# A change to a kernel

A Trainium2 kernel in raw Bass. Each change is traced through the code before it is run; then its result is given, and at the end why.

## The inputs

From the reference program:

~~~python
kernel_name = 'mk_macaron_d1_jaxref_r8_c119d0'
~~~

The reference program's inputs, by name, type and shape:

~~~text
L0_attn_hidden_states: float32 [4, 512, 256]
L0_attn_wq_a: float32 [256, 64]
L0_attn_q_a_norm_w: float32 [64]
L0_attn_wq_b: float32 [64, 2048]
L0_attn_wkv_a: float32 [256, 128]
L0_attn_kv_a_norm_w: float32 [64]
L0_attn_wkv_b: float32 [64, 2048]
L0_attn_wo: float32 [1024, 256]
L0_ffn_gate_kernel: float32 [256, 8]
L0_ffn_w0_kernel: float32 [8, 256, 512]
L0_ffn_w1_kernel: float32 [8, 256, 512]
L0_ffn_wo_kernel: float32 [8, 512, 256]
~~~

## The kernel

This version passes the check below. Parts that the changes do not touch are left out, as marked.

~~~python
import math
from contextlib import ExitStack
import numpy as np
import concourse.bass as bass
from concourse import mybir
F32 = mybir.dt.float32
F32R = mybir.dt.float32r
I32 = mybir.dt.int32
U32 = mybir.dt.uint32
ALU = mybir.AluOpType
ACT = mybir.ActivationFunctionType
AX = mybir.AxisListType
P = 128
B, S, D = 4, 512, 256
T = B * S
NT = T // P
GT = S // P
NG = NT // GT
KC = D // P
GN = (GT, 2)
E, TOPK, MLP = 8, 2, 512
MC = MLP // P
REGION = T + P
TILES = (T * TOPK + E * (P - 1)) // P
# ... lines 25 to 30 stand in the diff
HALF = ROPE // 2
PAIRS = NH // 2
SCALE = (HD + ROPE) ** -0.5
NPAIR = B * PAIRS
LN_EPS, RMS_EPS = 1e-5, 1e-6
F32_SHARED = 13 * S + P
PT_WORDS = 10 * GT * P
F32R_SHARED = 8 * S + PT_WORDS + B * GT * HD + 4 * 3 * P
BY_ACT, BY_DVE = (2, 3, 6), (0, 1, 4, 5, 7)
AHEAD = 3
def rope_tables():
    base, factor, fast, slow, orig, mscale = 10000.0, 40.0, 32.0, 1.0, 512, 0.707
# ... lines 43 to 53 left out
C_ID, C_UP, C_ONE = 0, P, 2 * P
# ... lines 55 to 63 left out
C_ALL = C_SIN + S
def constants():
    c = np.zeros((P, C_ALL), np.float32)
    c[:, C_ID:C_ID + P] = np.eye(P)
    c[:, C_UP:C_UP + P] = np.triu(np.ones((P, P)), 1)
    c[:, C_ONE:C_ONE + P] = 1.0
    c[:, C_IOTA:C_IOTA + E] = np.arange(E)
    c[:, C_BASE:C_BASE + E] = np.arange(E) * REGION
# ... lines 72 to 77 left out
    c[:, C_COS:C_SIN] = np.tile(cos.T, (4, 1))
    c[:, C_SIN:C_ALL] = np.tile(sin.T, (4, 1))
# ... lines 80 to 84 left out
    def step(self, ins):
        ins.then_inc(self.sem, 1)
        self.done += 1
    def settle(self):
        self.eng.wait_ge(self.sem, self.done)
def build(nc, x_in, wq_a, qn_w, wq_b, wkv_a, kvn_w, wkv_b, wo, gate, w0, w1, wout, const, ids_in, out):
    xs = nc.dram_tensor("rows_by_expert", [E * REGION + SPARE * P, ROW], F32, kind="Internal").ap()
    xd = nc.dram_tensor("x_after_moe", [T, D], F32, kind="Internal").ap()
    invd = nc.dram_tensor("inverse_sums", [NPAIR, 2 * S], F32, kind="Internal").ap()
    atd = nc.dram_tensor("attended_transposed", [B * PAIRS * P, S], F32, kind="Internal").ap()
    ctx = ExitStack()
    with ctx:
        def sb(name, shape, dt=F32):
            return ctx.enter_context(nc.sbuf_tensor(name, shape, dt))
# ... lines 99 to 102 left out
        bank = [ctx.enter_context(nc.psum_tensor(f"bank{k}", [P, 512], F32)) for k in range(8)]
        wraw = sb("expert_weights", [P, 2, WEXP])
        whi = sb("expert_weights_high", [P, 2 * WEXP], F32R)
        wlo_at = -(-nc.sbuf_base // 32) * 32
        wlo = sb("expert_weights_low", [P, 2 * WEXP], F32R)
        wlo_plain = nc.alloc_sbuf_tensor_at("expert_weights_low_plain", [P, 2 * WEXP], F32, offset=wlo_at)
        parts = sb("split_rows_and_inner", [P, 2 * (3 * D + MLP)], F32R)
        cst = sb("constants", [P, C_ALL])
        ids = sb("token_ids", [P, NT], I32)
        gate_sb = sb("gate_weights", [P, KC, E])
        wproj = sb("attention_in_weights", [P, KC, 3 * HD])
        norm_w = sb("latent_norm_weights", [P, 2])
        rows = [sb(f"rows{u}", [P, GT, TOPK, ROW]) for u in range(2)]
        wpair = sb("query_weights", [P, PAIRS, 3, P])
        rows.append(wpair[:, :, :, :].rearrange("p a s n -> p (a s n)")[:, 0:GT * TOPK * ROW]
# ... lines 118 to 123 stand in the diff
        split = nc.alloc_sbuf_tensor_at("shared_split", [P, F32R_SHARED], F32R, offset=shared_at + 4 * F32_SHARED)
        used = [0]
        def tiny(shape, dt=F32):
            n = int(np.prod(shape))
            v = small[:, used[0]:used[0] + n]
            used[0] += n
            assert used[0] <= 1160
            if dt != F32:
                v = v.bitcast(dt)
            names = "abcd"[:len(shape)]
            return v.rearrange(f"p ({' '.join(names)}) -> p {' '.join(names)}", **dict(zip(names, shape)))
        def area(at, shape, parts=P):
            n = int(np.prod(shape))
            v = shared[0:parts, at:at + n]
            names = "abcd"[:len(shape)]
            return v.rearrange(f"p ({' '.join(names)}) -> p {' '.join(names)}", **dict(zip(names, shape)))
        def split_area(t, at, shape):
# ... lines 141 to 147 stand in the diff
        kcos = cst[:, C_KCOS:C_KSIN].rearrange("p (t c) -> p t c", t=GT)
        ksin = cst[:, C_KSIN:C_COS].rearrange("p (t c) -> p t c", t=GT)
        qcos, qsin = cst[:, C_COS:C_SIN], cst[:, C_SIN:C_ALL]
        stats = tiny([GT, 6])
        mv = tiny([NT, 2])
        veps = tiny([NT])
        rstd = tiny([NT])
        logit = tiny([GT, E])
        top = tiny([GT, 8])
        topi = tiny([GT, 8], U32)
        topf = tiny([GT, TOPK])
        diff = tiny([GT])
        e2 = tiny([GT])
# ... lines 161 to 170 stand in the diff
        cnt = tiny([E])
        over = tiny([E, NT])
        ntile = tiny([E])
        tend = tiny([E])
        zero8 = tiny([E])
        cnt_i = tiny([E], I32)
        texp = tiny([TILES])
        tfirst = tiny([TILES])
        trow = tiny([TILES])
        row_tab = tiny([TILES], I32)
        exp_tab = tiny([TILES], I32)
# ... lines 182 to 192 left out
        xall = area(0, [NT, D])
        o = NT * D
        stage_q = area(o, [NH * 2 * HD])
        stage_kv = area(o + 2048, [NH * 2 * HD], HD)
        stage_o = area(o + 4096, [NH, D], HD)
# ... lines 198 to 200 left out
        o = 2 * GT * D
        ge_tab = area(o, [TILES, E])
        o = 2 * GT * D
        xslot = [area(o + k * ROW, [ROW]) for k in range(3)]
        o += 3 * ROW + 2
        gated = area(o, [MLP])
        inter = area(o + MLP, [MLP])
        ysb = [area(o + 2 * MLP + k * D, [D]) for k in range(3)]
# ... lines 209 to 223 left out
        xTh, xTl = (split_area(parts, k * 3 * D, [3, KC, P]) for k in range(2))
        interTh, interTl = (split_area(parts, 6 * D + k * MLP, [MC, P]) for k in range(2))
        late = wraw[:, :, :].rearrange("p a n -> p (a n)")
        xprep = [late[:, u * GT * D:(u + 1) * GT * D].rearrange("p (a n) -> p a n", a=GT) for u in range(2)]
        m = 2 * GT * D
# ... lines 229 to 237 left out
        x2group = [wlo_plain[:, 2 * B * S + k * GT * D:2 * B * S + (k + 1) * GT * D].rearrange("p (a n) -> p a n", a=GT)
                   for k in range(2)]
        xTr = [wvo[:, 0:KC * S // D, :].rearrange("p a n -> p (a n)").rearrange("p (c n) -> p c n", c=KC),
# ... lines 241 to 253 left out
        carry_ready, counts_psum, tables_ready, tails_zeroed = sems("carry_ready", 2), sems("counts_psum", 2), sems("tables_ready", 2), sems("tails_zeroed", 2)
# ... lines 255 to 309 left out
        def _(sp):
            sp.dma_start(cst[:, :], const).then_inc(const_in, 16)
# ... lines 312 to 322 left out
            sp.dma_start(stage_kv, wkv_b).then_inc(attw_in, 16)
            sp.dma_start(stage_o, wo.rearrange("(h v) n -> v h n", v=HD)).then_inc(attw_in, 16)
            def load_expert(f, e):
                to = wraw[:, bass.ds(e % 2, 1), :].rearrange("p a n -> p (a n)")
                for at, w, chunks, n in ((0, w0, KC, MLP), (KC * MLP, w1, KC, MLP), (2 * KC * MLP, wout, MC, D)):
                    sp.dma_start(to[:, at:at + chunks * n].rearrange("p (c n) -> p c n", c=chunks),
                                 w[bass.ds(e, 1)].rearrange("a (c p) n -> p (a c) n", p=P)).then_inc(w_in[f], 16)
            load_expert(0, 0)
            load_expert(0, 1)
            sp.dma_start(xd, x_in.rearrange("b s d -> (b s) d")).then_inc(xd_copied, 16)
            sp.wait_ge(zrow_ready, 2)
            for k in range(SPARE):
# ... lines 335 to 345 stand in the diff
                def load_rows(t, v, again):
                    at = sp.value_load(row_tab[0:1, bass.ds(t, 1)], min_val=0, max_val=E * REGION + (SPARE - 1) * P)
                    if again:
                        sp.wait_ge(tag_sb[f], t - 2)
                    sp.dma_start(xslot[v], xs[bass.ds(at, P), :]).then_inc(slots_in[f][v], 16)
                load_rows(0, 0, False)
                load_rows(1, 1, False)
                sp.wait_ge(wlo_ready[f], 2)
                sp.wait_ge(outer_low_ready[f], 1)
                sp.wait_ge(w_in[f], 2 * 48)
                load_expert(f, 2)
                def step(i, k):
                    t = i * 3 + k
                    if not isinstance(i, int) or t < TILES - 2:
                        load_rows(t + 2, (k + 2) % 3, not isinstance(i, int) or t > 0)
                    if is_first(i, k):
                        return
                    e = sp.value_load(load_tab[0:1, bass.ds(t, 1)], min_val=0, max_val=E - 2)
                    with sp.If(e > 0):
                        sp.wait_ge(wlo_ready[f], e * 2)
                        sp.wait_ge(outer_low_ready[f], e)
                        sp.wait_ge(w_in[f], e * 48 + 48)
                        load_expert(f, e + 1)
                expert_steps(sp, step)
                for v in range(3):
                    sp.wait_ge(added[f][v], 16 * TILES // 3)
            moe(0)
            def load_prep(g):
                if g > 1:
# ... lines 375 to 380 stand in the diff
            def spread(p, par):
                sp.wait_ge(invT_sb, p + 1)
                sp.dma_start(invd[p:p + 1, :].rearrange("a (k q) -> (a k) q", k=8), invT).then_inc(inv_stored, 16)
                sp.wait_ge(inv_stored, (p + 1) * 16)
                for hh in range(2):
                    sp.dma_start(inv[par][hh * HD:(hh + 1) * HD], invd[p:p + 1, hh * S:(hh + 1) * S].to_broadcast([HD, S])).then_inc(inv_in[par], 16)
            first = xd[0:S, :].rearrange("(t p) d -> p t d", p=P)
            for k in range(2):
                sp.dma_start(xprep[0][:, 2 * k:2 * k + 2, :], first[:, 2 * k:2 * k + 2, :]).then_inc(x_in_sem[2 * k], 16)
            for g in range(1, 3):
                load_prep(g)
            spread(0, 0)
            spread(1, 1)
            load_prep(3)
# ... lines 395 to 400 stand in the diff
                    sp.wait_ge(xn_ready[2], (g - 1) * GT // GN[1])
                sp.dma_start(x2group[g % 2], xd[g * S:(g + 1) * S, :]
                             .rearrange("(t p) d -> p t d", p=P)).then_inc(x_in_sem[g % 2], 16)
            def load_attended(g):
                if g > 1:
                    sp.wait_ge(wo_psum, (g - 1) * GT)
                for v in range(2):
                    sp.wait_ge(att_stored[v], 16 * (g + 1) * PAIRS // 2)
                sp.dma_start(attl[g % 2], atd[g * PAIRS * P:(g + 1) * PAIRS * P, :]
                             .rearrange("(a p) s -> p a s", p=P)).then_inc(attl_in[g % 2], 16)
            load_x(0)
            load_attended(0)
            load_x(1)
# ... lines 414 to 423 stand in the diff
                if g + 2 < NG:
                    load_attended(g + 2)
                    load_x(g + 2)
                elif g + 2 == NG:
                    sp.wait_ge(wo_psum, (g + 1) * GT)
                    load_expert(1, 0)
                    load_expert(1, 1)
            for u in range(2):
                sp.wait_ge(out_stored[u], 16 * NG // 2)
            moe(1)
        @block.gpsimd
        def _(pool):
            nc.gpsimd.memset(zrow[:, 0:D + 1], 0.0).then_inc(zrow_ready, 1)
            nc.gpsimd.memset(zrow[:, D + 1:ROW].bitcast(I32), SKIP).then_inc(zrow_ready, 1)
            def root(n, at, count):
                nc.gpsimd.tensor_tensor(rstd[:, bass.ds(at, count)], veps[:, bass.ds(at, count)],
                                        minus_half[:, 0:count], ALU.pow).then_inc(rstd_ready[n], 1)
            def scatter(f, g, ks=range(TOPK)):
# ... lines 442 to 444 left out
                for k in ks:
                    for j in range(GN[f]):
                        nc.gpsimd.indirect_dma_start(
                            out=xs, out_offset=bass.IndirectOffsetOnAxis(ap=slot[u][:, k, j:j + 1], axis=0),
                            in_=rows[u][:, j, k, :], in_offset=None).then_inc(scattered[f][u], 16)
            def add_results(f, dst):
                def outer_low(e):
                    par = e % 2
                    pool.wait_ge(whi_ready[f], e * 3 + 3)
                    nc.gpsimd.tensor_tensor(wlo[:, bass.ds(par * WEXP + 2 * WPIECE, WPIECE)],
                                            wraw[:, bass.ds(par, 1), 2 * WPIECE:3 * WPIECE].rearrange("p a n -> p (a n)"),
                                            whi[:, bass.ds(par * WEXP + 2 * WPIECE, WPIECE)].bitcast(F32),
                                            ALU.subtract).then_inc(outer_low_ready[f], 1)
                pool.wait_ge(tables_ready[f], 2)
                for t in range(TILES):
                    v = t % 3
                    if t + 1 < TILES:
                        e = pool.value_load(split_tab[0:1, t + 1:t + 2], min_val=0, max_val=E - 1)
# ... lines 463 to 466 left out
                    nc.gpsimd.indirect_dma_start(
                        out=dst, out_offset=bass.IndirectOffsetOnAxis(ap=tag[:, t, 1:2].bitcast(U32), axis=0),
                        in_=ysb[v], in_offset=None, bounds_check=T - 1, oob_is_err=False,
                        compute_op=ALU.add).then_inc(added[f][v], 16)
# ... lines 471 to 489 left out
            def rope_sum(p):
# ... lines 491 to 493 left out
                nc.gpsimd.tensor_tensor(rope, ropeA, ropeB, ALU.add).then_inc(rope_ready, 1)
# ... lines 495 to 503 left out
            def multiply(p, par):
# ... lines 505 to 508 left out
                nc.gpsimd.tensor_tensor(att[par], raw[par], inv[par], ALU.mult).then_inc(att_ready, 1)
# ... lines 510 to 521 left out
            def norm_tiles(g):
                pool.wait_ge(rstd_ready[1], g + 2)
                for j in range(GT):
                    x = xprep[g % 2][:, j, :]
                    ins = G.tensor_scalar(x, x, mv[:, j:j + 1, 0:1].rearrange("p a b -> p (a b)"),
                                          rstd[:, j:j + 1], ALU.subtract, ALU.mult)
                ins.then_inc(xn_ready[1], 1)
            def turn_keys(g):
                pool.wait_ge(proj_sb, g * 2 + 2)
                for n, (x, table) in enumerate(((HD, kcos), (HD + 1, ksin), (HD + 1, kcos), (HD, ksin))):
                    own.step(G.tensor_tensor(rt[n], proj[:, :, x:2 * HD:2], table, ALU.mult))
            def scale_keys(g):
                own.settle()
                pool.wait_ge(k_low, g * 3)
                for at in (0, 2 * HD):
                    G.tensor_tensor(keys[:, :, at:at + HALF], rt[0], rt[1], ALU.subtract)
                    G.tensor_tensor(keys[:, :, at + HALF:at + HD], rt[2], rt[3], ALU.add)
                pool.wait_ge(rms_ready, g + 1)
                for k in range(2):
                    G.tensor_tensor(cqn[:, :, k * HD:(k + 1) * HD], proj[:, :, 2 * HD:3 * HD],
                                    rrms[:, :, 1:2].to_broadcast([P, GT, HD]), ALU.mult)
                G.tensor_tensor(keys[:, :, HD:2 * HD], proj[:, :, 0:HD],
                                rrms[:, :, 0:1].to_broadcast([P, GT, HD]), ALU.mult).then_inc(keys_ready, 1)
# ... lines 545 to 559 left out
            def pair(p, par):
# ... lines 561 to 565 left out
                if p + 3 < NPAIR:
                    load_weights(p + 3, 1 - par)
                if p + 1 < NPAIR:
# ... lines 569 to 572 left out
                if b < B and j == 3:
                    root_latents(b)
                    turn_keys(b)
                if b < B and j == 4:
                    scale_keys(b)
                    keep_values(b)
                if p + 2 < NPAIR:
                    rope_sum(p + 2)
            for p in range(NPAIR):
                pair(p, p % 2)
            multiply(NPAIR - 2, 0)
            multiply(NPAIR - 1, 1)
# ... lines 585 to 590 stand in the diff
                    pool.wait_ge(veps_ready[2], g + 3)
                    root(2, 0, GN[1])
                scatter(1, g, (1,))
            for u in range(2):
                pool.wait_ge(out_stored[u], 16 * NG // 2)
            add_results(1, out.rearrange("b s d -> (b s) d"))
        @block.scalar
        def _(act):
            own = Steps(act, own_a)
            def copy_rows(f, g):
                act.wait_ge(xn_ready[2 * f], g + 1)
                to = rows[g % 3][:, 0:GN[f], :, :]
                nc.scalar.copy(to[:, :, 1, 0:D], to[:, :, 0, 0:D]).then_inc(xn_copied[f], 1)
# ... lines 604 to 637 left out
            def split_high(f, e, piece):
                par = e % 2
                nc.scalar.copy(whi[:, bass.ds(par * WEXP + piece * WPIECE, WPIECE)],
                               wraw[:, bass.ds(par, 1), piece * WPIECE:(piece + 1) * WPIECE]
# ... lines 642 to 654 left out
            def moe(f):
                def xt_high(t, v):
                    act.wait_ge(xt_psum[f], t + 1)
                    nc.scalar.copy(xTh[:, v, :, :].rearrange("p c n -> p (c n)"), bank[0][:, 0:D]).then_inc(xth_sb[f], 1)
# ... lines 659 to 661 left out
                def step(i, k):
                    t = i * 3 + k
                    if is_first(i, k):
                        xt_high(0, 0)
                    else:
                        e = act.value_load(split_tab[0:1, bass.ds(t, 1)], min_val=0, max_val=E - 1)
                        it_high(t - 1)
                    act.wait_ge(h0_psum[f], t + 1)
                    nc.scalar.activation(gated, bank[4][:, :], ACT.Silu).then_inc(silu_ready[f], 1)
                    if not is_last(i, k):
                        xt_high(t + 1, (k + 1) % 3)
                    if not is_first(i, k):
                        with act.If(e > 0):
                            act.wait_ge(w_in[f], e * 48 + 48)
                            split_high(f, e, 0)
                            split_high(f, e, 1)
                            act.wait_ge(y_psum[f], t)
                            split_high(f, e, 2)
                act.wait_ge(tables_ready[f], 2)
# ... lines 681 to 731 left out
            def pair(p, par):
                first, last = p == 0, p == NPAIR - 1
# ... lines 734 to 771 left out
            for p in range(NPAIR):
                pair(p, p % 2)
            take_inverse(NPAIR - 1)
# ... lines 775 to 789 left out
        def _(dve):
            own = Steps(dve, own_v)
            V = nc.vector
            def ln_stats(x, at, tiles, signal):
# ... lines 794 to 796 left out
                for j in range(tiles):
                    own.step(V.bn_aggr(mv[:, bass.ds(at + j, 1), :].rearrange("p a b -> p (a b)"), stats[:, j, :]))
                own.settle()
                ins = V.tensor_scalar(veps[:, bass.ds(at, tiles)],
                                      mv[:, bass.ds(at, tiles), 1:2].rearrange("p a b -> p (a b)"),
                                      LN_EPS, None, ALU.add)
# ... lines 803 to 806 left out
            def ln_rows(n, x, at, g, u):
                for j in range(GN[n // 2]):
                    ins = V.tensor_scalar(rows[u][:, j, 0, 0:D], x[:, j, :],
                                          mv[:, bass.ds(at + j, 1), 0:1].rearrange("p a b -> p (a b)"),
                                          rstd[:, bass.ds(at + j, 1)], ALU.subtract, ALU.mult)
# ... lines 812 to 819 left out
            def choose(f, g):
# ... lines 821 to 832 left out
                V.tensor_tensor(diff[:, 0:n].unsqueeze(2), top[:, 0:n, 1:2], top[:, 0:n, 0:1], ALU.subtract).then_inc(diff_ready[f], 1)
                own.settle()
                iota_b = iota_e.unsqueeze(1).to_broadcast([P, n, E])
                own.step(V.tensor_tensor(hot1[:, 0:n], iota_b, topf[:, 0:n, 0:1].to_broadcast([P, n, E]), ALU.is_equal))
                own.step(V.tensor_tensor(hot2[:, 0:n], iota_b, topf[:, 0:n, 1:2].to_broadcast([P, n, E]), ALU.is_equal))
                own.settle()
                V.tensor_tensor(mask[:, 0:n], hot1[:, 0:n], hot2[:, 0:n], ALU.add).then_inc(mask_ready[f], 1)
                to = rows[u][:, 0:n, :, :]
                dve.wait_ge(e2_ready[f], g + 1)
                own.step(V.tensor_scalar(den[:, 0:n], e2[:, 0:n], 1.0, None, ALU.add))
                own.settle()
                own.step(V.reciprocal(rden[:, 0:n], den[:, 0:n]))
                own.settle()
                V.tensor_scalar(to[:, :, 0, D:D + 1], rden[:, 0:n].unsqueeze(2), 0.5, None, ALU.mult)
                V.scalar_tensor_tensor(to[:, :, 1, D:D + 1], e2[:, 0:n].unsqueeze(2), 0.5, rden[:, 0:n].unsqueeze(2),
                                       ALU.mult, ALU.mult)
                for k in range(TOPK):
                    own.step(V.tensor_copy(to[:, :, k, D + 1:ROW].bitcast(I32),
                                           ids[:, bass.ds(g * n, n)].unsqueeze(2)))
# ... lines 852 to 862 stand in the diff
                own.step(V.tensor_reduce(slotf[:, 0, 0:n], pl1[:, 0:n], AX.X, ALU.add))
                own.step(V.tensor_reduce(slotf[:, 1, 0:n], pl2[:, 0:n], AX.X, ALU.add))
                own.settle()
                V.tensor_copy(slot[u][:, :, 0:n], slotf[:, :, 0:n]).then_inc(slots_ready[f], 1)
            def tables(f):
                dve.wait_ge(counts_psum[f], 1)
                own.step(V.tensor_copy(cnt, bank[3][:, 0:E]))
                own.settle()
                V.tensor_copy(cnt_i, cnt).then_inc(tables_ready[f], 1)
                own.step(V.tensor_tensor(over, cnt.unsqueeze(2).to_broadcast([P, E, NT]),
                                         cst[:, C_STEP:C_STEP + NT].unsqueeze(1).to_broadcast([P, E, NT]), ALU.is_gt))
                own.settle()
                own.step(V.tensor_reduce(ntile, over, AX.X, ALU.add))
# ... lines 876 to 878 left out
                own.step(V.tensor_tensor_scan(tend, ntile, zero8, 0.0, ALU.add, ALU.add))
                own.settle()
                own.step(V.tensor_tensor(ge_tab, cst[:, C_J:C_J + TILES].unsqueeze(2).to_broadcast([P, TILES, E]),
                                         tend.unsqueeze(1).to_broadcast([P, TILES, E]), ALU.is_ge))
                own.settle()
                own.step(V.tensor_reduce(texp, ge_tab, AX.X, ALU.add))
                own.settle()
                own.step(V.tensor_tensor(ge_tab, ge_tab, ntile.unsqueeze(1).to_broadcast([P, TILES, E]), ALU.mult))
                own.settle()
                own.step(V.tensor_reduce(tfirst, ge_tab, AX.X, ALU.add))
                own.settle()
                own.step(V.tensor_tensor(tfirst, cst[:, C_J:C_J + TILES], tfirst, ALU.subtract))
                own.step(V.tensor_scalar(trow, texp, float(REGION), None, ALU.mult))
                own.settle()
                own.step(V.scalar_tensor_tensor(trow, tfirst, float(P), trow, ALU.mult, ALU.add))
# ... lines 894 to 899 left out
                for ahead, tab in ((1, split_tab), (2, load_tab)):
# ... lines 901 to 903 left out
                    own.step(V.tensor_tensor(event, event, fresh, ALU.mult))
                    own.step(V.tensor_scalar(trow, texp, 1.0, None, ALU.add))
                    own.settle()
                    ins = V.tensor_tensor(tab, trow, event, ALU.mult)
                    if ahead == 1:
                        own.step(ins)
                    else:
                        ins.then_inc(tables_ready[f], 1)
            def split_low(f, e, piece):
                par = e % 2
                dve.wait_ge(whi_ready[f], e * 3 + piece + 1)
                V.tensor_tensor(wlo[:, bass.ds(par * WEXP + piece * WPIECE, WPIECE)],
                                wraw[:, bass.ds(par, 1), piece * WPIECE:(piece + 1) * WPIECE].rearrange("p a n -> p (a n)"),
                                whi[:, bass.ds(par * WEXP + piece * WPIECE, WPIECE)].bitcast(F32),
                                ALU.subtract).then_inc((wlo_ready if piece < 2 else outer_low_ready)[f], 1)
            def moe(f):
                def xt_low(t, v):
                    dve.wait_ge(xth_sb[f], t + 1)
                    V.tensor_tensor(xTl[:, v, :, :].rearrange("p c n -> p (c n)"), bank[0][:, 0:D],
# ... lines 923 to 927 left out
                def multiply(t):
                    dve.wait_ge(h1_psum[f], t + 1)
                    dve.wait_ge(silu_ready[f], t + 1)
                    V.tensor_tensor(inter, gated, bank[5][:, :], ALU.mult).then_inc(inter_ready[f], 1)
                def keep_tag(t, k):
                    V.tensor_copy(tag[:, bass.ds(t, 1), :].rearrange("p a b -> p (a b)").bitcast(I32),
                                  xslot[k % 3][:, D:ROW].bitcast(I32)).then_inc(tag_sb[f], 1)
                def scale(t, i, v):
# ... lines 936 to 939 left out
                    V.tensor_scalar(ysb[v], bank[7][:, 0:D], tag[:, bass.ds(t, 1), 0:1].rearrange("p a b -> p (a b)"),
                                    None, ALU.mult).then_inc(y_sb[f], 1)
# ... lines 942 to 947 left out
                def step(i, k):
                    t = i * 3 + k
                    if is_first(i, k):
                        xt_low(0, 0)
                    else:
                        e = dve.value_load(split_tab[0:1, bass.ds(t, 1)], min_val=0, max_val=E - 1)
                        it_low(t - 1)
                    if not is_last(i, k):
                        xt_low(t + 1, (k + 1) % 3)
                    multiply(t)
                    keep_tag(t, k)
                    if not is_first(i, k):
                        with dve.If(e > 0):
                            split_low(f, e, 0)
                        scale(t - 1, i, (k - 1) % 3)
                        with dve.If(e > 0):
                            split_low(f, e, 1)
                if f == 0:
                    for piece in range(3):
                        split_low(0, 0, piece)
                second_lows()
                dve.wait_ge(tables_ready[f], 2)
# ... lines 970 to 978 stand in the diff
            def norm_first(g):
                dve.wait_ge(rstd_ready[0], g + 1)
                norm_rows(0, g, xall[:, g * GT:(g + 1) * GT, :])
            first_stats(0)
            first_stats(1)
            norm_first(0)
            first_stats(2)
            xt_out(0, 0, xTr[0])
            for g in range(NG):
                if g + 1 < NG:
                    norm_first(g + 1)
# ... lines 990 to 999 left out
            for two in range(2):
                src = q_rope_w[:, :, :, HD + two:2 * HD:2]
                for hh in range(2):
                    at = hh * HD
                    V.tensor_copy(wpair[:, :, 0, at + two * HALF:at + (two + 1) * HALF], src[:, :, hh, :])
                    last = V.tensor_scalar(wpair[:, :, 1, at + (1 - two) * HALF:at + (2 - two) * HALF], src[:, :, hh, :],
                                           -1.0 if two else 1.0, None, ALU.mult)
# ... lines 1007 to 1014 left out
            def row_variance(g):
# ... lines 1016 to 1019 left out
                V.tensor_scalar(veps[:, 0:GT], mv[:, 0:GT, 1:2].rearrange("p a b -> p (a b)"),
                                LN_EPS, None, ALU.add).then_inc(veps_ready[1], 1)
            def norm_tiles(g, tiles):
                dve.wait_ge(rstd_ready[1], g + (2 if g > 0 or GT - 1 in tiles else 1))
                for j in tiles:
                    x = xprep[g % 2][:, j, :]
                    ins = V.tensor_scalar(x, x, mv[:, j:j + 1, 0:1].rearrange("p a b -> p (a b)"),
                                          rstd[:, j:j + 1], ALU.subtract, ALU.mult)
                ins.then_inc(xn_ready[1], 1)
            def latent_variance(g):
                dve.wait_ge(squares_sb, g + 1)
                own.step(V.tensor_reduce(ssq, psq[:, :, 0:3:2, :], AX.X, ALU.add))
                own.settle()
                V.tensor_scalar(rvar, ssq, 1.0 / HD, RMS_EPS, ALU.mult, ALU.add).then_inc(var2_ready, 1)
            def turn_keys(n):
                x, table = ((HD, kcos), (HD + 1, ksin), (HD + 1, kcos), (HD, ksin))[n]
                own.step(V.tensor_tensor(rt[n], proj[:, :, x:2 * HD:2], table, ALU.mult))
            def sum_keys(g):
                own.settle()
                dve.wait_ge(v_kept, g)
                for at in (0, 2 * HD):
                    own.step(V.tensor_tensor(keys[:, :, at:at + HALF], rt[0], rt[1], ALU.subtract))
                    own.step(V.tensor_tensor(keys[:, :, at + HALF:at + HD], rt[2], rt[3], ALU.add))
            def scale_latents(g):
                dve.wait_ge(rms_ready, g + 1)
                for k in range(2):
                    own.step(V.tensor_tensor(cqn[:, :, k * HD:(k + 1) * HD], proj[:, :, 2 * HD:3 * HD],
                                             rrms[:, :, 1:2].to_broadcast([P, GT, HD]), ALU.mult))
            def scale_values(g):
                V.tensor_tensor(keys[:, :, HD:2 * HD], proj[:, :, 0:HD],
                                rrms[:, :, 0:1].to_broadcast([P, GT, HD]), ALU.mult).then_inc(keys_ready, 1)
# ... lines 1051 to 1073 left out
            def first_rows(half):
# ... lines 1075 to 1082 left out
                V.tensor_scalar(veps[:, 2 * half:2 * half + 2],
                                mv[:, 2 * half:2 * half + 2, 1:2].rearrange("p a b -> p (a b)"),
                                LN_EPS, None, ALU.add).then_inc(veps_ready[1], 1)
# ... lines 1086 to 1101 left out
            def row_max(s, k):
                dve.wait_ge(s_psum, s + 1)
                V.tensor_reduce(negmax[:, k % 8:k % 8 + 1], bank[k % 4][:, :], AX.X, ALU.max, negate=True).then_inc(max_ready, 1)
            def ropes(p, which):
                if which == 0:
# ... lines 1107 to 1109 left out
                    V.tensor_tensor(ropeA, bank[7][:, :], qcos, ALU.mult).then_inc(ropeA_sb, 1)
                else:
                    dve.wait_ge(qb_psum, p + 1)
                    V.tensor_tensor(ropeB, bank[7][:, :], qsin, ALU.mult).then_inc(ropeB_sb, 1)
# ... lines 1114 to 1134 left out
            def pair(p, par):
                first, last = p == 0, p == NPAIR - 1
                for k in range(8):
# ... lines 1138 to 1142 left out
                    if k == (5 if first else 4) and not among(p, NPAIR - 2, NPAIR - 1):
                        ropes(p + 2, 0)
                    if k == 7 and not among(p, NPAIR - 2, NPAIR - 1):
# ... lines 1146 to 1154 left out
                        prepare(p // PAIRS + 1, p % PAIRS, k)
            ropes(0, 0)
            ropes(0, 1)
            norm_tiles(1, range(GT))
            dve.wait_ge(v_kept, 1)
            latent_lower(0, 0, 0)
            latent_lower(0, 0, 1)
            row_max(0, 0)
            row_max(1, 1)
            row_max(2, 2)
            for p in range(NPAIR):
# ... lines 1166 to 1172 stand in the diff
                h, first = t // half, t % half == 0
                x = x2group[t // GT % 2]
                if t % GT == 0:
                    dve.wait_ge(x_in_sem[t // GT % 2], (t // GT // 2 + 4) * 16)
                dve.wait_ge(wo_psum, t + 1)
                j = t % GT
                V.tensor_tensor(x[:, j, :], x[:, j, :], bank[5 + j % 2][:, 0:D], ALU.add).then_inc(x2_ready, 1)
                if first:
                    if h > 1:
                        find_slots(1, h - 2)
                    if h > 0:
# ... lines 1184 to 1203 left out
        def _(pe):
            mm, tr = nc.tensor.matmul, nc.tensor.transpose
            def xn_transpose(n, g):
                pe.wait_ge(xn_ready[n], g + 1)
                for c, freed in ((0, xn_sb0[n]), (1, xn_sb1[n])):
                    pe.wait_ge(freed, g)
                    for j in range(GN[n // 2]):
                        last = tr(bank[c][:, j * P:(j + 1) * P], rows[g % 3][:, j, 0, c * P:(c + 1) * P], ident)
                    last.then_inc(xn_psum[n], 1)
            def logits(f, g):
                pe.wait_ge(xn_sb0[2 * f], g + 1)
                pe.wait_ge(xn_sb1[2 * f], g + 1)
                for j in range(GN[f]):
                    for c in range(KC):
                        last = mm(bank[2][:, j * E:(j + 1) * E], xTr[f][:, c, j * P:(j + 1) * P], gate_sb[:, c, :],
                                  start=(c == 0), stop=(c == KC - 1))
                last.then_inc(logits_psum[f], 1)
            def ranks(f, g):
# ... lines 1222 to 1236 stand in the diff
            def moe(f):
                def xt(i, k, c):
                    t, v = i * 3 + k, k % 3
                    if c == 0:
                        pe.wait_ge(slots_in[f][v], (i + k // 3 + 1) * 16)
                        pe.wait_ge(xt_sb[f], t)
                    last = tr(bank[0][:, c * P:(c + 1) * P], xslot[v][:, c * P:(c + 1) * P], ident)
                    if c == KC - 1:
                        last.then_inc(xt_psum[f], 1)
                def inner_transpose(t, c):
                    if c == 0:
                        pe.wait_ge(inter_ready[f], t + 1)
                        pe.wait_ge(it_sb[f], t)
                    last = tr(bank[6][:, c * P:(c + 1) * P], inter[:, c * P:(c + 1) * P], ident)
                    if c == MC - 1:
                        last.then_inc(it_psum[f], 1)
                def hidden(t, v, at, part, between):
# ... lines 1254 to 1259 left out
                    for c in range(KC):
                        high, low = xTh[:, v, c, :], xTl[:, v, c, :]
                        w = at + (part * KC + c) * MLP
                        mm(b[:, :], high, whi[:, bass.ds(w, MLP)], start=(c == 0), stop=False)
                        between(2 * c)
                        mm(b[:, :], high, wlo[:, bass.ds(w, MLP)], start=False, stop=False)
                        between(2 * c + 1)
                        last = mm(b[:, :], low, whi[:, bass.ds(w, MLP)], start=False, stop=(c == KC - 1))
                    last.then_inc(signal[f], 1)
                def outer(t, at):
                    pe.wait_ge(it_sb[f], t + 1)
                    pe.wait_ge(y_sb[f], t)
                    for c in range(MC):
                        w = at + 2 * KC * MLP + c * D
                        mm(bank[7][:, 0:D], interTh[:, c, :], whi[:, bass.ds(w, D)], start=(c == 0), stop=False)
                        mm(bank[7][:, 0:D], interTh[:, c, :], wlo[:, bass.ds(w, D)], start=False, stop=False)
                        last = mm(bank[7][:, 0:D], interTl[:, c, :], whi[:, bass.ds(w, D)], start=False, stop=(c == MC - 1))
                    last.then_inc(y_psum[f], 1)
                def expert_of(t):
                    return pe.value_load(exp_tab[0:1, bass.ds(t, 1)], min_val=0, max_val=E - 1)
# ... lines 1280 to 1315 left out
                pe.wait_ge(tables_ready[f], 2)
# ... lines 1317 to 1326 left out
            def fold_transpose(k, b, src, at):
                pe.wait_ge(scaled_w, 2 if k == 2 else 1)
                pe.wait_ge(wt_sb, 2 if k == 2 else 0)
                for h in range(NH):
                    last = tr(bank[b + h // 8][0:HD, (h % 8) * HD:(h % 8 + 1) * HD], src[:, h, at:at + HD], ident[0:HD, 0:HD])
# ... lines 1332 to 1347 left out
            for h in range(NH):
                for k in range(2):
                    last = mm(bank[6 + h // 8][k * HD:(k + 1) * HD, (h % 8) * HD:(h % 8 + 1) * HD], qnT[:, h, :], knT[:, h, :],
# ... lines 1351 to 1353 left out
            pe.wait_ge(tables_ready[0], 1)
            for h in range(NH):
                a = h // 2
                last = mm(bank[a // 2][(h % 2) * HD:(h % 2 + 1) * HD, (a % 2) * D:(a % 2 + 1) * D], vT[:, h, :], stage_o[:, h, :],
# ... lines 1358 to 1363 left out
            keep_busy(12, 3)
            def turn_rows(g, c, b):
                pe.wait_ge(xn_ready[1], g + 2)
                for j in range(GT):
                    last = tr(bank[b][:, j * P:(j + 1) * P], xprep[g % 2][:, j, c * P:(c + 1) * P], ident)
                last.then_inc(xn_psum[1], 1)
            def turn_first():
                for half in range(2):
                    pe.wait_ge(xn_ready[1], half + 1)
                    for c in range(KC):
                        for j in (2 * half, 2 * half + 1):
                            last = tr(bank[c][:, j * P:(j + 1) * P], xprep[0][:, j, c * P:(c + 1) * P], ident)
                        if half == 1:
                            last.then_inc(xn_psum[1], 1)
            def project(g, half, b):
                pe.wait_ge(xn_sb0[1], g + 1)
                pe.wait_ge(xn_sb1[1], g + 1)
                for j in range(2):
                    for c in range(KC):
                        last = mm(bank[b][:, j * 3 * HD:(j + 1) * 3 * HD],
                                  xnT[:, c, (2 * half + j) * P:(2 * half + j + 1) * P], wproj[:, c, :], start=(c == 0), stop=(c == KC - 1))
                last.then_inc(proj_psum, 1)
            def turn_keys(g, n, b):
                pe.wait_ge(keys_ready, g + 1)
                for j in range(GT):
                    src = (keys[:, j, 0:P], cqn[:, j, :], keys[:, j, HD:HD + P])[n]
                    last = tr(bank[b][:, j * P:(j + 1) * P], src, ident)
# ... lines 1391 to 1394 left out
            keep_busy(5, 7)
            for n, b in ((0, 4), (1, 6), (2, 5)):
                turn_keys(0, n, b)
            def queries(p, par, part):
# ... lines 1399 to 1409 left out
                mm(bank[7][:, :], wch[par][:, part, :], src, start=True, stop=False)
                mm(bank[7][:, :], wcl[par][:, part, :], src, start=False, stop=True)\
                    .then_inc((qa_psum, qb_psum, qz_psum)[part], 1)
            def scores(p, par, k):
# ... lines 1414 to 1421 left out
                mm(bank[k % 4][:, :], q_high, high, start=True, stop=False)
                mm(bank[k % 4][:, :], q_high, low, start=False, stop=False)
                mm(bank[k % 4][:, :], q_low, high, start=False, stop=True).then_inc(s_psum, 1)
            def transposed(p, k, first):
# ... lines 1426 to 1431 left out
                for c in range(GT):
                    last = tr(bank[4 + k % 2][:, c * P:(c + 1) * P], prob[k % 4][:, c * P:(c + 1) * P], ident)
# ... lines 1434 to 1445 left out
            def attend(p, par):
# ... lines 1447 to 1451 left out
                for half in range(2):
                    for c in range(GT):
                        for hh in range(2):
                            a, b = (pT_place(par, half * 4 + n * 2 + hh) for n in range(2))
                            last = mm(bank[6][hh * HD:(hh + 1) * HD, half * 2 * P:(half + 1) * 2 * P].rearrange("p (t n) -> p t n", t=2),
                                      values[:, p // PAIRS, c, :], pT[:, a:b + 1:b - a, c, :], start=(c == 0), stop=(c == GT - 1))
                last.then_inc(o_psum, 1)
            def inverse_transpose(p, par):
                pe.wait_ge(pinv_ready, p + 1)
                tr(bank[7][0:8, 0:P], pinv[par], ident).then_inc(invT_psum, 1)
            def pair(p, par):
                first, last = p == 0, p == NPAIR - 1
                b, j = p // PAIRS + 1, p % PAIRS
                for k in range(8):
# ... lines 1466 to 1480 left out
                    if k == (4 if first else 3) and p + 2 < NPAIR:
# ... lines 1482 to 1492 left out
                    if k == 6 and p + 2 < NPAIR:
# ... lines 1494 to 1504 left out
            keep_busy(3, 1)
# ... lines 1506 to 1508 left out
            for p in range(NPAIR):
                pair(p, p % 2)
            pe.wait_ge(invT_sb, NPAIR - 1)
            inverse_transpose(NPAIR - 1, 1)
            attend(NPAIR - 1, 1)
            half = GN[1]
            for t in range(NT):
# ... lines 1516 to 1518 left out
                if t == 1:
                    pe.wait_ge(raw_sb, NPAIR)
                pe.wait_ge(x2_ready, max(t - 1, 0))
                for a in range(PAIRS):
                    last = mm(bank[5 + j % 2][:, 0:D], attl[g % 2][:, a, j * P:(j + 1) * P], wvo[:, a, :],
                              start=(a == 0), stop=(a == PAIRS - 1))
                last.then_inc(wo_psum, 1)
                if t % half == 0:
                    if h > 1:
                        ranks(1, h - 2)
                    if h > 0:
                        xn_transpose(2, h - 1)
                elif h > 0:
                    logits(1, h - 1)
            end = NT // half - 1
            keep_busy(3, 4)
            xn_transpose(2, end)
            ranks(1, end - 1)
            logits(1, end)
# ... lines 1538 to 1544 stand in the diff
        "L0_ffn_w1_kernel", "L0_ffn_wo_kernel"]
def kernel(**inputs):
    import concourse.bacc as bacc
    from concourse.bass_utils import run_bass_kernel_spmd
    nc = bacc.Bacc("TRN2", target_bir_lowering=False, num_devices=1)
    const, ids = constants()
    arrays = {name: np.ascontiguousarray(inputs[name]) for name in _INS}
    arrays["const_tables"], arrays["token_ids_in"] = const, ids
    args = [nc.dram_tensor(n, a.shape, mybir.dt.from_np(a.dtype), kind="ExternalInput").ap() for n, a in arrays.items()]
    out = nc.dram_tensor("out", (B, S, D), F32, kind="ExternalOutput").ap()
    build(nc, *args, out)
    r = run_bass_kernel_spmd(nc, [arrays], core_ids=[0])
    return r.results[0]["out"]
~~~

## The check

Each version is built for the chip and then run in the instruction-level simulator with its race detector on. The run must end, and the outputs must be finite and agree with the reference within bounds. A version can fail by a data race, a semaphore race, a deadlock, NaN or inf, wrong values, a read of memory that it has not written, or a refusal by the build. The simulator fills memory that was never written with NaN and refuses most reads of bytes that still belong to an earlier tile.

## Change 1, to the kernel above

~~~diff
--- before.py
+++ after.py
@@ -25,6 +25,7 @@
 SPARE = TILES - T * TOPK // P
 ROW = D + 2
 SKIP = 1 << 20
+TAGS = 8
 WEXP = 2 * KC * MLP + MC * D
 WPIECE = WEXP // 3
 NH, HD, ROPE = 16, 64, 64
@@ -118,6 +119,7 @@
                     .rearrange("p (t k n) -> p t k n", t=GT, k=TOPK))
         wvo = sb("value_out_weights", [P, PAIRS, D])
         zrow = sb("empty_rows", [P, ROW])
+        rank_ops = sb("rank_operands", [P, 2 * P + GT * E + E], F32R)
         small = sb("small", [P, 1160])
         shared_at = -(-nc.sbuf_base // 32) * 32
         shared = sb("shared", [P, F32_SHARED + F32R_SHARED])
@@ -141,7 +143,7 @@
             n = int(np.prod(shape))
             names = "abcd"[:len(shape)]
             return t[:, at:at + n].rearrange(f"p ({' '.join(names)}) -> p {' '.join(names)}", **dict(zip(names, shape)))
-        ident, upper, ones = (cst[:, c:c + P] for c in (C_ID, C_UP, C_ONE))
+        ident = cst[:, C_ID:C_ID + P]
         iota_e = cst[:, C_IOTA:C_IOTA + E]
         region_at = cst[:, C_BASE:C_BASE + E]
         minus_half = cst[:, C_HALF:C_HALF + NT]
@@ -161,10 +163,11 @@
         den = tiny([GT])
         rden = tiny([GT])
         hot1, hot2 = tiny([GT, E]), tiny([GT, E])
-        mask = tiny([GT, E])
         msum = tiny([E])
-        carry = tiny([E])
         place = tiny([GT, E])
+        upper_r, ones_r = rank_ops[:, 0:P], rank_ops[:, P:2 * P]
+        mask = rank_ops[:, 2 * P:2 * P + GT * E].rearrange("p (t e) -> p t e", e=E)
+        carry = rank_ops[:, 2 * P + GT * E:2 * P + GT * E + E]
         pl1, pl2 = tiny([GT, E]), tiny([GT, E])
         slotf = tiny([TOPK, GT])
         slot = [tiny([TOPK, GT], U32) for _ in range(3)]
@@ -335,11 +338,12 @@
                 at = E * REGION + k * P
                 sp.dma_start(xs[at:at + P, :], zrow[:, :]).then_inc(tails_zeroed[0], 16)
             def moe(f):
-                sp.wait_ge(tables_ready[f], 1)
-                for e in range(E):
-                    n = sp.value_load(cnt_i[0:1, e:e + 1], min_val=0, max_val=T)
-                    sp.dma_start(xs[bass.ds(n + e * REGION, P), :], zrow[:, :]).then_inc(tails_zeroed[f], 16)
-                sp.wait_ge(tails_zeroed[f], 16 * (E if f else E + SPARE))
+                if f == 0:
+                    sp.wait_ge(tables_ready[f], 1)
+                    for e in range(E):
+                        n = sp.value_load(cnt_i[0:1, e:e + 1], min_val=0, max_val=T)
+                        sp.dma_start(xs[bass.ds(n + e * REGION, P), :], zrow[:, :]).then_inc(tails_zeroed[f], 16)
+                    sp.wait_ge(tails_zeroed[f], 16 * (E + SPARE))
                 for u in range(3):
                     sp.wait_ge(scattered[f][u], 16 * GN[f] * TOPK * ((NT // GN[f] + 2 - u) // 3))
                 sp.wait_ge(tables_ready[f], 2)
@@ -375,6 +379,10 @@
                     sp.wait_ge(xn_psum[1], 2 * (g - 2) + 2)
                 sp.dma_start(xprep[g % 2], xd[g * S:(g + 1) * S, :]
                              .rearrange("(t p) d -> p t d", p=P)).then_inc(x_in_sem[g % 2], 16)
+            def empty_tags(p):
+                n = E * REGION // NPAIR
+                sp.dma_start(xs[p * n:(p + 1) * n, D:ROW].rearrange("(p k) c -> p k c", k=TAGS),
+                             zrow[0:n // TAGS, D:ROW].unsqueeze(1).to_broadcast([n // TAGS, TAGS, 2])).then_inc(tails_zeroed[1], 16)
             def store(p, par):
                 sp.wait_ge(att_ready, p + 1)
                 sp.dma_start(atd[p * P:(p + 1) * P, :], att[par]).then_inc(att_stored[par], 16)
@@ -395,6 +403,7 @@
             for p in range(NPAIR - 4):
                 store(p, p % 2)
                 spread(p + 2, p % 2)
+                empty_tags(p)
             def load_x(g):
                 if g > 1:
                     sp.wait_ge(out_stored[g % 2], 16)
@@ -414,10 +423,12 @@
             for p in (NPAIR - 4, NPAIR - 3):
                 store(p, p % 2)
                 spread(p + 2, p % 2)
+                empty_tags(p)
             sp.wait_ge(o_psum, NPAIR)
             load_attended(1)
             for p in (NPAIR - 2, NPAIR - 1):
                 store(p, p % 2)
+                empty_tags(p)
             for g in range(NG):
                 sp.wait_ge(x2_ready, g * GT + GT)
                 sp.dma_start(out[g].rearrange("(t p) d -> p t d", p=P), x2group[g % 2]).then_inc(out_stored[g % 2], 16)
@@ -585,6 +596,7 @@
             for g in range(2):
                 pool.wait_ge(veps_ready[2], g + 1)
                 root(2, 0, GN[1])
+            pool.wait_ge(tails_zeroed[1], 16 * NPAIR)
             for g in range(NT // GN[1]):
                 scatter(1, g, (0,))
                 if g + 2 < NT // GN[1]:
@@ -852,11 +864,11 @@
             def find_slots(f, g):
                 u, n = g % 3, GN[f]
                 dve.wait_ge(ranks_psum[f], g + 1)
-                own.step(V.tensor_reduce(msum, mask[:, 0:n].rearrange("p t e -> p e t"), AX.X, ALU.add))
+                own.step(V.tensor_reduce(msum, mask[:, 0:n].bitcast(F32).rearrange("p t e -> p e t"), AX.X, ALU.add))
                 own.step(V.tensor_tensor(place[:, 0:n], bank[3][:, 0:n * E].rearrange("p (t e) -> p t e", e=E),
                                          region_at.unsqueeze(1).to_broadcast([P, n, E]), ALU.add))
                 own.settle()
-                V.tensor_tensor(carry, carry, msum, ALU.add).then_inc(carry_ready[f], 1)
+                V.tensor_tensor(carry, carry.bitcast(F32), msum, ALU.add).then_inc(carry_ready[f], 1)
                 own.step(V.tensor_tensor(pl1[:, 0:n], place[:, 0:n], hot1[:, 0:n], ALU.mult))
                 own.step(V.tensor_tensor(pl2[:, 0:n], place[:, 0:n], hot2[:, 0:n], ALU.mult))
                 own.settle()
@@ -970,9 +982,10 @@
                 expert_steps(dve, step)
                 it_low(TILES - 1)
                 scale(TILES - 1, TILES // 3 - 1, (TILES - 1) % 3)
-            own.step(V.memset(carry, 0.0))
             own.step(V.memset(zero8, 0.0))
             dve.wait_ge(const_in, 48)
+            own.step(V.tensor_copy(rank_ops[:, 0:2 * P], cst[:, C_UP:C_UP + 2 * P]))
+            own.step(V.tensor_scalar(carry, iota_e, 0.0, None, ALU.mult))
             def first_stats(g):
                 dve.wait_ge(x_in_sem[g], 16)
                 ln_stats(xall[:, g * GT:(g + 1) * GT, :], g * GT, GT, veps_ready[0])
@@ -1166,7 +1179,7 @@
                 pair(p, p % 2)
             invert_sums(NPAIR - 1, 1)
             take_output(NPAIR - 1, 1)
-            own.step(V.memset(carry, 0.0))
+            own.step(V.tensor_scalar(carry, iota_e, 0.0, None, ALU.mult))
             own.settle()
             half = GN[1]
             for t in range(NT):
@@ -1222,15 +1235,15 @@
                 pe.wait_ge(mask_ready[f], g + 1)
                 pe.wait_ge(carry_ready[f], g)
                 n = GN[f]
-                mm(bank[3][:, 0:n * E], upper, mask[:, 0:n].rearrange("p t e -> p (t e)"), start=True, stop=False)
+                mm(bank[3][:, 0:n * E], upper_r, mask[:, 0:n].rearrange("p t e -> p (t e)"), start=True, stop=False)
                 for j in range(n - 1):
-                    mm(bank[3][:, (j + 1) * E:n * E].rearrange("p (t e) -> p t e", e=E), ones,
+                    mm(bank[3][:, (j + 1) * E:n * E].rearrange("p (t e) -> p t e", e=E), ones_r,
                        mask[:, j:j + 1, :].to_broadcast([P, n - 1 - j, E]), start=False, stop=False)
-                mm(bank[3][:, 0:n * E].rearrange("p (t e) -> p t e", e=E), ones,
+                mm(bank[3][:, 0:n * E].rearrange("p (t e) -> p t e", e=E), ones_r,
                    carry.unsqueeze(1).to_broadcast([P, n, E]), start=False, stop=True).then_inc(ranks_psum[f], 1)
             def counts(f):
                 pe.wait_ge(carry_ready[f], NT // GN[f])
-                mm(bank[3][:, 0:E], ones, carry, start=True, stop=True).then_inc(counts_psum[f], 1)
+                mm(bank[3][:, 0:E], ones_r, carry, start=True, stop=True).then_inc(counts_psum[f], 1)
             def keep_busy(count, b):
                 for n in range(count):
                     mm(bank[b][:, :], ident, cst[:, C_COS:C_COS + S], start=True, stop=True)
@@ -1538,7 +1551,7 @@
             keep_busy(2, 4)
             ranks(1, end)
             counts(1)
-            keep_busy(14, 4)
+            keep_busy(10, 4)
             moe(1)
 _INS = ["L0_attn_hidden_states", "L0_attn_wq_a", "L0_attn_q_a_norm_w", "L0_attn_wq_b", "L0_attn_wkv_a",
         "L0_attn_kv_a_norm_w", "L0_attn_wkv_b", "L0_attn_wo", "L0_ffn_gate_kernel", "L0_ffn_w0_kernel",
~~~

### Trace

1. The hunks, in order.
- `TAGS = 8`, a new constant.
- `rank_ops`, a new SBUF tensor, F32R, [128, 296].
- The names `upper` and `ones` are dropped.
- `mask` and `carry` move from `small` into `rank_ops`; `upper_r` and `ones_r` are new views of it.
- SP `moe`: the tail zeroing, the wait `tables_ready[f] >= 1` and the `tails_zeroed` wait stay for f = 0 only.
- `empty_tags(p)`: a DMA from `zrow` into columns D:ROW of `xs`, incrementing `tails_zeroed[1]` by 16.
- Three call sites of `empty_tags`.
- Pool waits for `tails_zeroed[1] >= 16 * NPAIR` before `scatter(1, ...)`.
- `find_slots` reads `mask` and `carry` through `.bitcast(F32)`.
- VectorE fills `upper_r` and `ones_r`, and zeroes `carry` as `iota_e * 0.0`, at two places.
- `ranks` and `counts` use the F32R operands, into `bank[3]`.
- `keep_busy(14, 4)` becomes `keep_busy(10, 4)`.

2. Shapes of `empty_tags`. REGION = 2048 + 128 = 2176, E * REGION = 17408, PAIRS = 8, NPAIR = 32. So n = 544 and n // TAGS = 68, both exact. The destination is [68, 8, 2]: p = 0 covers rows 0 to 543, p = 16 rows 8704 to 9247, p = 31 rows 16864 to 17407. Every element is named once and the spare tiles from row 17408 are untouched. The source is partitions 0 to 67 of `zrow`, repeated 8 times with a step of 0 in a later dimension. The Trainium skill, DMA: Bandwidth & Descriptors, allows a source to repeat, and sets k from the slowest dimension: the largest divisor of 68 up to 16 is 4. With k = 4 only the full 16 means landed. Each DMA has 544 runs of 8 bytes, 136 per engine, far from 65,535.

3. Count on `tails_zeroed[1]`. The loop `range(NPAIR - 4)` gives p = 0 to 27, the next sites give 28, 29 and 30, 31. That is 32 DMAs and 512 in total. The old f = 1 increments are removed, so nothing else adds. The Pool wait is `16 * NPAIR` = 512, the full sum, so early partial increments cannot satisfy it. No other wait on this semaphore is printed.

4. Can that Pool wait block for ever? `empty_tags(31)` follows `store(31, 1)`, which waits for `att_ready >= 32`. Pool increments it in `multiply(NPAIR - 1, 1)`, ahead of the new wait. SP also passes `o_psum >= NPAIR` and `load_attended(1)`, which waits for `att_stored[v] >= 16 * 2 * 8 // 2` = 128, met by the stores of p = 0 to 15. None of these needs `scatter(1, ...)`. The two `root(2, ...)` calls come before the wait, so the first `rstd_ready[2]` signals are not held back. No cycle appears.

5. Ordering of the new writes to `xs`. Earlier accesses are the layer-0 scatters, the tail zeroing and `load_rows`. SP `moe(0)` waits for `scattered[0][u]` and `tails_zeroed[0] >= 16 * (E + SPARE)`, and ends on `added[0][v] >= 16 * TILES // 3`. TILES = (4096 + 1016) // 128 = 39, so the value is 208, which is 13 DMAs per v. The last add follows the compute on the last slot, so every load has landed before `empty_tags(0)` is issued. The read of `zrow` is behind `sp.wait_ge(zrow_ready, 2)`. The later writer `scatter(1, g)` is behind the 512 wait. SP's layer-1 `load_rows` is behind `scattered[1][u]`, whose DMAs were issued after that wait, so removing the `tails_zeroed[1]` wait on SP leaves the chain intact.

6. The other removed wait, `tables_ready[1] >= 1`, guarded the `cnt_i` reads, which are gone for f = 1. The wait `tables_ready[f] >= 2` still precedes the `row_tab` reads. `tables` still increments twice.

7. What do tail rows hold in layer 1? The gate column becomes 0.0 and the id column SKIP, but columns 0:D are no longer zeroed. A tile of expert e reads rows e * REGION + 128 k onward, up to 128 * ceil(cnt1[e] / 128). Layer 0 wrote rows 0 to cnt0[e] - 1 by scatter and rows cnt0[e] to cnt0[e] + 127 by zeroing. Layer 1 writes rows 0 to cnt1[e] - 1. A row never written is read only if 128 * ceil(cnt1 / 128) > cnt0 + 128 while cnt1 is not a multiple of 128.

8. Is that condition met? The average count is 4096 / 8 = 512.
- cnt0 = 500, cnt1 = 520: rows up to 639 are read, rows up to 627 are written, so rows 628 to 639 are unwritten.
- cnt0 = 520, cnt1 = 530: rows up to 647 are written, and the read is covered.
- cnt0 = 500, cnt1 = 505: the read ends at 511, covered.

The fault needs a multiple of 128 strictly above cnt0 and below cnt1 for one expert, that is, a count that rises across a tile boundary. The counts depend on the inputs, and the input generator is not printed. Both layers sum to 4096 and both use the one `gate_sb`, with tokens changed in between. Some experts therefore gain rows. With eight experts and counts around 512, itself a boundary, one upward crossing is likely but not certain.

9. What follows from such a read? `xs` is `kind="Internal"` DRAM, and memory never written holds NaN. `sp.dma_start(xslot[v], xs[bass.ds(at, P), :])` reads NaN in columns 0:256 of the tail rows. The loaded tile is consumed by `tr(bank[0]..., xslot[v][:, c * P:(c + 1) * P], ident)`. The Trainium skill, TensorE: Matmul & The Clock Gate, describes a transpose as a matmul against the identity; it does not say whether a NaN spreads to other rows. NaN times the gate 0.0 stays NaN. The final scatter drops the tail rows, since SKIP exceeds `bounds_check=T - 1`. The output could stay finite, yet the load itself is a read of unwritten memory. The old code avoided it by zeroing whole rows from cnt1[e].

10. `rank_ops` writers and readers. C_UP = 128 and C_ONE = 256 are adjacent, so the copy of 256 columns fills `upper_r` and then `ones_r`, after `const_in >= 48`. PE reads them after `mask_ready`, which VectorE increments in `choose` after `own.settle()` calls covering both new steps. `carry` is written under its own name before the first `ranks`. `iota_e` is 0 to 7, so the product is 0. The second zeroing is followed by `own.settle()`; lines ordering it after `counts(0)` are unchanged in position, behind VectorE's `counts_psum[0]` wait in `tables`.

11. F32R legality and values. All writes use the F32R view, as `wlo` does in `split_low`; VectorE reads use the bitcast. Both matmul operands are F32R. Masks are 0 or 1, and `carry` per partition reaches at most 16, so the values are small whole numbers. The moving operands with a broadcast step of 0 are new in F32R; the Trainium skill does not say whether that is restricted. Start flags on `bank[3]` are unchanged.

12. Space and warm-up. `rank_ops` adds 296 * 4 = 1184 bytes per partition. The size of `small` is unchanged, and `shared_at` is recomputed after the allocation. `keep_busy` carries no semaphore, so the count of 10 alters timing only.

13. Weighing. Semaphore counts, orderings and shapes close. The one fault found is step 8: whenever an expert's count crosses a tile boundary upward, layer 1 loads data columns of `xs` that nobody wrote, on every schedule. It depends on the inputs. It is met first at the load, as an unwritten read; NaN on the way would be its second form. A pass remains possible if no count crosses. A build refusal over F32R broadcast operands or space ranks lower. The forecast is a read of unwritten memory in layer 1.

Verdict before the run: it reads memory that it has not written, or goes out of bounds (chance of passing: 30 in 100).

### Result

The version produced NaN or inf.

~~~text
NonfiniteError: rows_by_expert has 3328 nan elements, 10.077519379844961%
~~~

## Trying a fix

Step 8 found it. 3328 of 33024 elements are 10.0775 percent of one [128, 258] load from `rows_by_expert`: 13 whole data rows of 256 columns, with both tag columns written. `empty_tags` must empty entire rows, still ahead of layer 1's scatters.

~~~diff
--- before.py
+++ after.py
@@ -382,6 +382,6 @@
             def empty_tags(p):
                 n = E * REGION // NPAIR
-                sp.dma_start(xs[p * n:(p + 1) * n, D:ROW].rearrange("(p k) c -> p k c", k=TAGS),
-                             zrow[0:n // TAGS, D:ROW].unsqueeze(1).to_broadcast([n // TAGS, TAGS, 2])).then_inc(tails_zeroed[1], 16)
+                sp.dma_start(xs[p * n:(p + 1) * n, :].rearrange("(p k) c -> p k c", k=TAGS),
+                             zrow[0:n // TAGS, :].unsqueeze(1).to_broadcast([n // TAGS, TAGS, ROW])).then_inc(tails_zeroed[1], 16)
             def store(p, par):
                 sp.wait_ge(att_ready, p + 1)
~~~

All 17408 expert rows now receive zeros and SKIP before layer 1's scatters, whatever the counts, and the spare rows keep layer 0's filling. The 32 increments, the wait for 512 and the ordering behind `moe(0)` are unchanged. The new risk is a refusal of the wider copy, whose destination is now contiguous while its source repeats, or a later fault that the NaN stop hid. Both look less likely than a pass. Chance of passing: 86 in 100.

The patched version passed the check.

The run confirms that filling whole rows cures the fault in the simulator; the patched version was not run on a chip. No wait is added, and the early emptying stays; only the tag-only width is given up, 1032 bytes a row in place of 8. "`empty_tags` must empty entire rows" is too strong: another ordered writer of columns 0:D would do. The F32R hunks were not tested alone.

## Why change 1 failed

The deciding rule is the check's: memory never written holds NaN. Before the change, `sp.dma_start(xs[bass.ds(n + e * REGION, P), :], zrow[:, :])` for f = 1 covered 128 whole rows from each layer-1 count, which protected the whole-tile reads of `load_rows`.

On a chip (not run), those rows would hold stale bytes, and SKIP beyond `bounds_check=T - 1` drops their own results. Whether a stale NaN reaches other rows through the transpose is unsettled here.

The trace in hindsight. Steps 7 and 8 decided it: rows whose columns 0:D nobody wrote are loaded once an expert's count rises past a multiple of 128 without ending on one. The numbers 544, 68, 512, 39, 208 and 1184 recount correctly.

Step 13 is false in "NaN on the way would be its second form": the first report is itself a NaN count. The verdict's class, a read of unwritten memory, was therefore wrong, though the fault it traced was the right one. Its "whenever an expert's count crosses a tile boundary upward" is also too broad: by step 7 a layer-1 count that is itself a multiple of 128 loads no unwritten row.

Step 8 guessed the crossing from inputs that are not printed; the 13 rows confirm it. Step 10 relied on a left-out call of `tables`. Step 5, and with it the patch's "ordering behind `moe(0)`", relied on a wait ahead of the adds in `add_results` that is not printed. The patched version keeps `rank_ops` and the F32R broadcast operands, which settles the build and space doubts of steps 11 to 13 for the build and simulator only.

To carry over. When a change narrows a padding fill of a DRAM scratch tensor to some columns while a later DMA still loads whole tiles, name the writer of the other columns for every row that a data-dependent count can reach, including counts larger than in the earlier pass.
